# A change to a kernel

A Trainium2 kernel in Tile for eight cores. Each change is traced through the code before it is run; then its result is given, and at the end why.

## The inputs

From the reference program:

~~~python
kernel_name = 'mk_adj_ffn_d1_adj_r2_e1c5f3'
_drawn_inputs = setup_float32
def setup_float32(seed: int=0):
    np.random.seed(seed)
    _w = jnp.asarray
    def _rec_inputs():
        import jax
        import jax.numpy as jnp
        _gk = jax.random.key(0)
        x = -0.0002928 + 1 * jax.random.normal(jax.random.fold_in(_gk, 1), (4096, 256), jnp.float32)
        _w = (1.0 + jnp.arange(4096, dtype=jnp.float32)) ** (-0.5)
        _w = _w / _w.mean()
        _pij = jnp.clip(0.000976562 * _w[:, None] * _w[None, :], 0.0, 1.0)
        _a = jax.random.uniform(jax.random.fold_in(_gk, 2), (4096, 4096)) < _pij
        _a = jnp.logical_or(_a, jnp.eye(4096, dtype=bool))
        _af = _a.astype(jnp.float32)
        _af = _af * jax.random.uniform(jax.random.fold_in(_gk, 3), (4096, 4096), jnp.float32, 0.05, 1)
        adj = _af
        return (x, adj)
    x, adj = _rec_inputs()
    def _L0_gnn_setup():
        import jax, jax.numpy as jnp
        import numpy as np
        N = 4096
        IN_C = 256
        OUT_C = 256
        key = jax.random.key(0)
        k1, k2, k3 = jax.random.split(key, 3)
        x = jax.random.normal(k1, (N, IN_C), dtype=jnp.float32)
        adj = jax.random.uniform(k2, (N, N), dtype=jnp.float32)
        w = jax.random.uniform(k3, (IN_C, OUT_C), dtype=jnp.float32)
        return {'x': x, 'adj': adj, 'w': w}
    _L0_gnn_all = _L0_gnn_setup()
    _L0_gnn_in = {k: v for k, v in _L0_gnn_all.items() if k in ('w',)}
    del _L0_gnn_all
    def _L0_ffn_setup():
        import jax, jax.numpy as jnp
        import numpy as np
        B, S, H, E, K = (8, 2048, 256, 8, 2)
        key = jax.random.key(0)
        ks = jax.random.split(key, 7)
        s_h = 1.0 / np.sqrt(H)
        s_2h = 1.0 / np.sqrt(2 * H)
        return {'x': jax.random.normal(ks[0], (B, S, H), dtype=jnp.float32), 'gate_w': jax.random.uniform(ks[1], (H, E), minval=-s_h, maxval=s_h, dtype=jnp.float32), 'gate_b': jax.random.uniform(ks[2], (E,), minval=-s_h, maxval=s_h, dtype=jnp.float32), 'w1': jax.random.uniform(ks[3], (E, H, 2 * H), minval=-s_h, maxval=s_h, dtype=jnp.float32), 'b1': jax.random.uniform(ks[4], (E, 2 * H), minval=-s_h, maxval=s_h, dtype=jnp.float32), 'w2': jax.random.uniform(ks[5], (E, 2 * H, H), minval=-s_2h, maxval=s_2h, dtype=jnp.float32), 'b2': jax.random.uniform(ks[6], (E, H), minval=-s_2h, maxval=s_2h, dtype=jnp.float32)}
    _L0_ffn_all = _L0_ffn_setup()
    _L0_ffn_in = {k: v for k, v in _L0_ffn_all.items() if k in ('gate_w', 'gate_b', 'w1', 'b1', 'w2', 'b2')}
    del _L0_ffn_all
    return {'x': x, 'adj': adj, 'L0_gnn_w': _L0_gnn_in['w'], 'L0_ffn_gate_w': _L0_ffn_in['gate_w'], 'L0_ffn_gate_b': _L0_ffn_in['gate_b'], 'L0_ffn_w1': _L0_ffn_in['w1'], 'L0_ffn_b1': _L0_ffn_in['b1'], 'L0_ffn_w2': _L0_ffn_in['w2'], 'L0_ffn_b2': _L0_ffn_in['b2']}
def setup_float32(seed=0):
    import zlib
    import numpy as np
    out = dict(_drawn_inputs(seed))
    spreads = {}
    factors = {'L0_ffn_gate_b': 3.717, 'L0_ffn_b1': 8.0, 'L0_ffn_b2': 7.128}
    for name, (base, spread) in spreads.items():
        noise = np.random.default_rng([zlib.crc32(name.encode()), seed]).standard_normal(out[name].shape)
        drawn = base * np.exp(spread * noise) if base else spread * noise
        out[name] = jnp.asarray(drawn.astype(out[name].dtype))
    for name, factor in factors.items():
        out[name] = (out[name] * factor).astype(out[name].dtype)
    return out
def setup_inputs():
    return {k: jnp.asarray(v).astype(jnp.bfloat16) for k, v in setup_float32(0).items()}
~~~

## The kernel

This version passes the check below.

~~~python
from concourse import bass, mybir
from concourse.libnrt import (
    PhysicalAddress,
    get_dma_mask_from_physical,
    logical_to_physical_core_id,
)
from concourse.masks import make_identity, make_upper_triangular
F32 = mybir.dt.float32
BF = mybir.dt.bfloat16
U32 = mybir.dt.uint32
I32 = mybir.dt.int32
ACT = mybir.ActivationFunctionType
ALU = mybir.AluOpType
AX = mybir.AxisListType
NCORES = 8
P = 128
N = 4096
ROWS = N // NCORES
NT = ROWS // P
C = 256
E = 8
F = 512
NF = F // P
EPS = 1e-5
CAP = 64
ND = 1
def input_shard_spec():
    return {"adj": (("core_a", "core_b", "hbm"), None)}
def kernel(tc, ins, outs):
    nc = tc.nc
    x, adj, out = ins["x"], ins["adj"], outs[0]
    groups = [list(range(NCORES))]
    ET = mybir.EngineType
    with (
        tc.sbuf_pool(name="sb", bufs=1) as sb,
        tc.sbuf_pool(name="wk", bufs=2) as wk,
        tc.psum_pool(name="psa", bufs=4) as pa_,
        tc.psum_pool(name="psb", bufs=4) as pb_,
    ):
        nc.scalar.preload_act_table_set("natural_log_exp_and_others")
        HW = ROWS // 2
        TH = NT // 2
        xo = sb.tile([P, NT, C], BF, name="xo")
        identb = sb.tile([P, P], BF, name="identb")
        make_identity(nc, identb[:])
        identf = sb.tile([P, P], F32, name="identf")
        epsc = sb.tile([P, 1], F32, name="epsc")
        nc.vector.memset(epsc[:], EPS)
        CH = 1024
        NCH = N // CH
        nb = CH // P
        a = sb.tile([P, NT, N], BF, name="a")
        xa = sb.tile([P, NCORES, NT, C], BF, name="xa")
        xr = x.rearrange("(r t p) c -> p r t c", t=NT, p=P)
        wg = sb.tile([P, 2, C], BF, name="wg")
        gw = sb.tile([P, 2, E], BF, name="gw")
        gb = sb.tile([P, E], BF, name="gb")
        nc.gpsimd.memset(gb[:], 0.0)
        b1r = sb.tile([E * NF, P], BF, name="b1r")
        b2 = sb.tile([P, 2, C], BF, name="b2")
        nc.gpsimd.memset(b2[:], 0.0)
        w1 = sb.tile([P, E, 2, F], BF, name="w1")
        w2 = sb.tile([P, E, NF, C], BF, name="w2")
        def behind(load, ins_):
            if ins_ is not None:
                tc.add_manual_dep(
                    load.ins, ins_.ins.name,
                    mybir.DependencyInfo(mybir.DependencyClass.Sync, mybir.DependencyReason.DATA),
                    reason="keep the DMA queues short for the exchange",
                )
        def cuts(q):
            c = q % NCH
            n = 2 if q in (7, 15) else 1
            return [(c * CH + i * CH // n, c * CH + (i + 1) * CH // n) for i in range(n)]
        def load_a(q, after=None):
            t, c = divmod(q, NCH)
            for j0, j1 in cuts(q):
                behind(nc.sync.dma_start(out=a[:, t, j0:j1], in_=adj[t * P:(t + 1) * P, j0:j1]), after)
        def load_x(g, t, after=None, r0=0, r1=4):
            rs = slice(4 * g + r0, 4 * g + r1)
            behind(nc.sync.dma_start(out=xa[:, rs, t, :], in_=xr[:, rs, t, :]), after)
        def load_small(after):
            behind(nc.sync.dma_start(out=wg[:], in_=ins["L0_gnn_w"].rearrange("(k p) c -> p k c", p=P)), after)
            nc.sync.dma_start(out=gw[:], in_=ins["L0_ffn_gate_w"].rearrange("(k p) e -> p k e", p=P))
            nc.sync.dma_start(out=gb[0:1, :], in_=ins["L0_ffn_gate_b"].rearrange("(o e) -> o e", o=1))
            nc.sync.dma_start(out=b1r[:], in_=ins["L0_ffn_b1"].rearrange("e (f p) -> (e f) p", p=P))
            for i in range(2):
                nc.sync.dma_start(out=b2[i * E:(i + 1) * E, i, :], in_=ins["L0_ffn_b2"][:, :])
        def load_w():
            for g in range(4):
                nc.sync.dma_start(
                    out=w1[:, 2 * g:2 * g + 2, :, :],
                    in_=ins["L0_ffn_w1"][2 * g:2 * g + 2].rearrange("e (k p) f -> p e k f", p=P),
                )
                nc.sync.dma_start(
                    out=w2[:, 2 * g:2 * g + 2, :, :],
                    in_=ins["L0_ffn_w2"][2 * g:2 * g + 2].rearrange("e (k p) c -> p e k c", p=P),
                )
        mv = sb.tile([P, NT, 2], F32, name="mv")
        ve = sb.tile([P, NT], F32, name="ve")
        sts = sb.tile([P, NT, 6], F32, name="sts")
        def stats(hf):
            for t in range(hf * TH, (hf + 1) * TH):
                nc.vector.bn_stats(out=sts[:, t, :], in_=xo[:, t, :])
        def means(hf):
            for t in range(hf * TH, (hf + 1) * TH):
                nc.vector.bn_aggr(out=mv[:, t, :], in_=sts[:, t, :])
        def variances(hf):
            sl = slice(hf * TH, (hf + 1) * TH)
            nc.vector.tensor_scalar(out=ve[:, sl], in0=mv[:, sl, 1], scalar1=EPS, scalar2=None, op0=ALU.add)
        at = sb.tile([P, N // P, ROWS], BF, name="at")
        degp = sb.tile([P, NT, NCH + 1], F32, name="degp")
        nc.gpsimd.memset(degp[:], 0.0)
        deg = sb.tile([P, NT], F32, name="deg")
        dinv = sb.tile([P, NT], F32, name="dinv")
        sbo = sb.tile([P, 2, 2, TH], F32, name="sbo")
        yo = sb.tile([P, NT, C], BF, name="yo")
        y = sb.tile([P, N // P, C], BF, name="y")
        sgs = [sb.tile([P, NCORES, 2 * TH], F32, name=f"sg{hf}") for hf in range(2)]
        pts = {}
        def rowsum(q):
            t, c = divmod(q, NCH)
            for n, (j0, j1) in enumerate(cuts(q)):
                junk = wk.tile([P, CH], BF, name="junk")
                nc.vector.tensor_scalar(
                    out=junk[:, 0:j1 - j0], in0=a[:, t, j0:j1], scalar1=1.0, scalar2=0.0,
                    op0=ALU.mult, op1=ALU.add, accum_out=degp[:, t, c + n:c + n + 1],
                )
        def flip(q):
            t, c = divmod(q, NCH)
            pts[q] = pa_.tile([P, nb, P], BF, name="pt", tag="A")
            for k in range(nb):
                nc.tensor.transpose(pts[q][:, k, :], a[:, t, c * CH + k * P:c * CH + (k + 1) * P], identb[:])
        def flipped(q, part=0, parts=1):
            t, c = divmod(q, NCH)
            w = nb // parts
            k0 = part * w
            nc.scalar.activation(
                at[:, c * nb + k0:c * nb + k0 + w, t * P:(t + 1) * P], pts[q][:, k0:k0 + w, :], ACT.Copy
            )
        last = [None]
        def scales_a(hf):
            sl = slice(hf * TH, (hf + 1) * TH)
            nc.vector.tensor_reduce(out=deg[:, sl], in_=degp[:, sl, :], axis=AX.X, op=ALU.add)
            q = wk.tile([P, TH], F32, name="q")
            nc.vector.scalar_tensor_tensor(out=q[:], in0=deg[:, sl], scalar=1.0, in1=ve[:, sl], op0=ALU.add, op1=ALU.mult)
            lq = wk.tile([P, TH], F32, name="lq")
            last[0] = nc.scalar.activation(lq[:], q[:], ACT.Ln)
            nc.scalar.activation(sbo[:, hf, 0, :], lq[:], ACT.Exp, scale=-0.5)
            nc.vector.scalar_tensor_tensor(
                out=sbo[:, hf, 1, :], in0=mv[:, sl, 0], scalar=-1.0, in1=sbo[:, hf, 0, :], op0=ALU.mult, op1=ALU.mult
            )
        def scales_b(cc, hf):
            inc = cc.remote_dma_broadcast_einops(
                sgs[hf][:], sbo[:, hf, :, :].rearrange("p a t -> p (a t)"), remote_sem=cc.sems[hf], repeat="R p f -> S p R f"
            )
            return inc, last[0]
        def own(hf):
            sl = slice(hf * TH, (hf + 1) * TH)
            for tt in range(TH):
                t = hf * TH + tt
                nc.gpsimd.tensor_scalar(
                    out=yo[:, t, :], in0=xo[:, t, :], scalar1=sbo[:, hf, 0, tt:tt + 1], scalar2=sbo[:, hf, 1, tt:tt + 1],
                    op0=ALU.mult, op1=ALU.add,
                )
            ld = wk.tile([P, TH], F32, name="ld")
            nc.scalar.activation(ld[:], deg[:, sl], ACT.Ln, bias=1.0)
            nc.scalar.activation(dinv[:, sl], ld[:], ACT.Exp, scale=-0.5)
        def spread(hf):
            pass
        def scaled(hf, tt, r, eng):
            o, i = y[:, r * NT + hf * TH + tt, :], xa[:, r, hf * TH + tt, :]
            sc, bi = sgs[hf][:, r, tt:tt + 1], sgs[hf][:, r, TH + tt:TH + tt + 1]
            if eng is nc.scalar:
                nc.scalar.activation(o, i, ACT.Identity, scale=sc, bias=bi)
            else:
                eng.tensor_scalar(out=o, in0=i, scalar1=sc, scalar2=bi, op0=ALU.mult, op1=ALU.add)
        ac = [[pb_.tile([P, HW], F32, name=f"ac{half}{k}", tag="B") for k in range(2)] for half in range(2)]
        aggT = sb.tile([P, 2, ROWS], BF, name="aggT")
        JS = [(r, tt) for g in range(2) for tt in range(TH) for r in range(4 * g, 4 * g + 4)]
        def gnn(hf, half, w0, w1_, js):
            for r, tt in js:
                J = r * NT + hf * TH + tt
                for k in range(2):
                    nc.tensor.matmul(
                        ac[half][k][:, w0:w1_], lhsT=y[:, J, k * P:(k + 1) * P],
                        rhs=at[:, J, half * HW + w0:half * HW + w1_],
                        start=(hf == 0 and (r, tt) == JS[0] and w0 == 0),
                        stop=(hf == 1 and (r, tt) == JS[-1]),
                    )
        def gnn_own(half):
            for k in range(2):
                for t in range(half * TH, (half + 1) * TH):
                    nc.tensor.matmul(
                        ac[half][k][:, (t - half * TH) * P:(t - half * TH + 1) * P], lhsT=yo[:, t, k * P:(k + 1) * P], rhs=identb[:],
                        start=False, stop=False,
                    )
        def gnn_out(half):
            i0 = half * HW
            if half == 0:
                nc.vector.tensor_copy(aggT[:, 0, i0:i0 + HW], ac[half][0][:])
            else:
                nc.scalar.activation(aggT[:, 0, i0:i0 + HW], ac[half][0][:], ACT.Copy)
            nc.scalar.activation(aggT[:, 1, i0:i0 + HW], ac[half][1][:], ACT.Copy)
        xm1 = sb.tile([P, NT, C], F32, name="xm1")
        h = sb.tile([P, NT, C], F32, name="h")
        acc = sb.tile([P, NT, C], F32, name="acc")
        ob = sb.tile([P, NT, C], BF, name="ob")
        xnT = sb.tile([P, 2, ROWS], BF, name="xnT")
        wt = sb.tile([P, NT, E], F32, name="wt")
        iota8 = sb.tile([P, E], F32, name="iota8")
        xn = sb.tile([P, NT, C], BF, name="xn")
        upper = sb.tile([P, P], BF, name="upper")
        slots = sb.tile([P, CAP], BF, name="slots")
        HF = N // 2
        sel = a[:, 0, 0:HF].rearrange("p (t e s) -> p t e s", t=NT, e=E)
        selw = a[:, 0, HF:N].rearrange("p (t e s) -> p t e s", t=NT, e=E)
        back = a[:, 1, 0:HF].rearrange("p (g e s) -> p g e s", g=2, e=E)
        xg = a[:, 2, 0:N].rearrange("p (g k e i s) -> p g k e i s", g=2, k=2, e=E, i=2)
        ys = a[:, 3, 0:N].rearrange("p (g e c) -> p g e c", g=2, e=E)
        wT = sb.tile([P, 2, P], BF, name="wT")
        wb = sb.tile([P, 2, 2, E], BF, name="wb")
        peak = sb.tile([1, 2], F32, name="peak")
        over = sb.tile([1, 1], I32, name="over")
        ones = sb.tile([P, P], BF, name="ones")
        b1T = sb.tile([P, E * NF], F32, name="b1T")
        sent = [(0, 2), (2, 3), (3, 4)]
        gbufs = [sb.tile([P, NCORES - 1, t1 - t0, C], BF, name=f"gbuf{t0}") for t0, t1 in sent]
        zs, tmp = {}, {}
        def ep_z(p, pool, tag, split=False):
            for i in range(2):
                t = 2 * p + i
                if split or i == 0:
                    z = pool.tile([P, 1 if split else 2, C], F32, name="z", tag=tag)
                zs[t] = z[:, 0 if split else i, :]
                for k in range(2):
                    nc.tensor.matmul(
                        zs[t], lhsT=aggT[:, k, t * P:(t + 1) * P], rhs=wg[:, k, :], start=(k == 0), stop=(k == 1)
                    )
        def ep_x(t):
            ex = wk.tile([P, C], F32, name="ex")
            nc.scalar.activation(ex[:], zs[t], ACT.Exp, scale=dinv[:, t:t + 1])
            tmp["x", t] = ex
        def ep_m(t):
            ex = tmp.pop(("x", t))
            m = wk.tile([P, C], F32, name="m")
            nc.vector.scalar_tensor_tensor(
                out=m[:], in0=ex[:], scalar=1.0, in1=xm1[:, t, :], op0=ALU.min, op1=ALU.add
            )
            tmp[t] = m
        def ep_r(t):
            rl = wk.tile([P, C], F32, name="rl")
            nc.scalar.activation(rl[:], zs.pop(t), ACT.Relu, scale=dinv[:, t:t + 1])
            tmp["r", t] = rl
        def ep_add(t, eng):
            eng.tensor_add(h[:, t, :], tmp.pop(t)[:], tmp.pop(("r", t))[:])
        def ep_sum(t):
            st = wk.tile([P, 6], F32, name="st2")
            nc.vector.bn_stats(out=st[:], in_=h[:, t, :])
            tmp["st", t] = st
        def ep_mean(t):
            mv2 = wk.tile([P, 2], F32, name="mv2")
            nc.vector.bn_aggr(out=mv2[:], in_=tmp.pop(("st", t))[:])
            tmp[t] = mv2
        def ep_rs(t):
            mv2 = tmp[t]
            rs = wk.tile([P, 1], F32, name="rs")
            nc.scalar.activation(rs[:], mv2[:, 1:2], ACT.Ln, bias=epsc[:])
            rs2 = wk.tile([P, 1], F32, name="rs2")
            nc.scalar.activation(rs2[:], rs[:], ACT.Exp, scale=-0.5)
            tmp[t] = (mv2, rs2)
        def ep_n(t):
            mv2, rs2 = tmp.pop(t)
            nc.vector.tensor_scalar(
                out=xn[:, t, :], in0=h[:, t, :], scalar1=mv2[:, 0:1], scalar2=rs2[:], op0=ALU.subtract, op1=ALU.mult
            )
        def ep_t(t, pool, tag):
            px = pool.tile([P, 2, P], BF, name="px", tag=tag)
            for k in range(2):
                nc.tensor.transpose(px[:, k, :], xn[:, t, k * P:(k + 1) * P], identb[:])
            nc.vector.tensor_copy(xnT[:, :, t * P:(t + 1) * P], px[:])
        def gate_top(p, pool, tag):
            lg = pool.tile([P, 2, E], F32, name="lg", tag=tag)
            for i in range(2):
                t = 2 * p + i
                for k in range(2):
                    nc.tensor.matmul(
                        lg[:, i, :], lhsT=xnT[:, k, t * P:(t + 1) * P], rhs=gw[:, k, :], start=(k == 0), stop=False
                    )
                nc.tensor.matmul(lg[:, i, :], lhsT=upper[:], rhs=gb[:], start=False, stop=True)
            mx = wk.tile([P, 2, E], F32, name="mx")
            ix = wk.tile([P, 2, E], U32, name="ix")
            for i in range(2):
                nc.vector.max(mx[:, i, :], lg[:, i, :])
            for i in range(2):
                nc.vector.max_index(ix[:, i, :], mx[:, i, :], lg[:, i, :])
            ixf = wk.tile([P, 2, 2], F32, name="ixf")
            nc.vector.tensor_copy(ixf[:], ix[:, :, 0:2].rearrange("p n j -> p j n"))
            oh = wk.tile([P, 2, 2, E], F32, name="oh")
            nc.vector.tensor_tensor(
                out=oh[:].rearrange("p j n e -> p (j n) e"),
                in0=iota8[:].unsqueeze(1).to_broadcast([P, 4, E]),
                in1=ixf[:].rearrange("p j n -> p (j n)").unsqueeze(2).to_broadcast([P, 4, E]),
                op=ALU.is_equal,
            )
            mk = wk.tile([P, 2, E], BF, name="mk")
            nc.vector.tensor_add(mk[:], oh[:, 0, :, :], oh[:, 1, :, :])
            dm = wk.tile([P, 2], F32, name="dm")
            nc.vector.tensor_sub(dm[:], mx[:, :, 1], mx[:, :, 0])
            tmp["gate", p] = (dm, oh, mk)
        def gate_e(p):
            dm, oh, _ = tmp["gate", p]
            e2 = wk.tile([P, 2], F32, name="e2")
            nc.scalar.activation(e2[:], dm[:], ACT.Exp)
            tmp["exp", p] = e2
        def gate_p(p):
            p1 = wk.tile([P, 2], F32, name="p1")
            nc.vector.tensor_scalar(out=p1[:], in0=tmp["exp", p][:], scalar1=1.0, scalar2=None, op0=ALU.add)
            tmp["p1", p] = p1
        def gate_r(p):
            gg = wk.tile([P, 2, 2], F32, name="gg")
            nc.vector.reciprocal(gg[:, 0, :], tmp.pop(("p1", p))[:])
            tmp["soft", p] = (tmp["exp", p], gg, tmp["gate", p][1])
        def gate_w(p):
            e2, gg, oh = tmp["soft", p]
            nc.gpsimd.tensor_mul(gg[:, 1, :], gg[:, 0, :], e2[:])
            nc.gpsimd.tensor_tensor(
                out=oh[:].rearrange("p j n e -> p (j n) e"), in0=oh[:].rearrange("p j n e -> p (j n) e"),
                in1=gg[:].rearrange("p j n -> p (j n)").unsqueeze(2).to_broadcast([P, 4, E]),
                op=ALU.mult,
            )
            nc.gpsimd.tensor_add(wt[:, 2 * p:2 * p + 2, :], oh[:, 0, :, :], oh[:, 1, :, :])
            nc.gpsimd.tensor_add(wb[:, p, :, :], oh[:, 0, :, :], oh[:, 1, :, :])
        def gate_b(p, pool, tag):
            wp = pool.tile([2 * E, P], BF, name="wp", tag=tag)
            nc.tensor.transpose(wp[:], wb[:, p, :, :].rearrange("p n e -> p (n e)"), identb[:])
            nc.vector.tensor_copy(wT[0:2 * E, p, :], wp[:])
        def rank(p, pool, tag):
            mk = tmp["gate", p][2]
            rk = pool.tile([P, 2, 2, E], F32, name="rk", tag=tag)
            nc.tensor.matmul(rk[:, 0, :, :], lhsT=upper[:], rhs=mk[:], start=True, stop=True)
            nc.tensor.matmul(rk[:, 1, :, :], lhsT=ones[:], rhs=mk[:], start=True, stop=True)
            r1 = wk.tile([P, 2, E], BF, name="r1")
            nc.vector.tensor_tensor(out=r1[:], in0=rk[:, 0, :, :], in1=mk[:], op=ALU.mult)
            tmp["rank", p] = r1
            tmp["count", p] = rk
        def highest(p):
            nc.vector.tensor_reduce(
                out=peak[:, p:p + 1], in_=tmp["count", p][0:1, 1, :, :].rearrange("p n e -> p (n e)"), axis=AX.X, op=ALU.max
            )
        def low(p):
            return ND if p == 0 else 0
        def halves(p):
            return ((low(p), E // 2), (E // 2, E))
        def select(p, g):
            r1 = tmp["rank", p]
            e0, e1 = halves(p)[g]
            nc.vector.tensor_tensor(
                out=sel[:, 2 * p:2 * p + 2, e0:e1, :],
                in0=slots[:].unsqueeze(1).unsqueeze(1).to_broadcast([P, 2, e1 - e0, CAP]),
                in1=r1[:, :, e0:e1].unsqueeze(3).to_broadcast([P, 2, e1 - e0, CAP]),
                op=ALU.is_equal,
            )
        def weigh(p, i):
            e0 = low(p)
            nc.gpsimd.tensor_tensor(
                out=selw[:, 2 * p + i, e0:, :], in0=sel[:, 2 * p + i, e0:, :],
                in1=wt[:, 2 * p + i, e0:].unsqueeze(2).to_broadcast([P, E - e0, CAP]),
                op=ALU.mult,
            )
        def pick(p, g, k, eng, pool, tag):
            e0, e1 = halves(p)[g]
            if pool is not None:
                gp = pool.tile([P, 2, e1 - e0, CAP], F32, name="gp", tag=tag)
            else:
                gp = banks[2 * g + k][:, 0:2 * (e1 - e0) * CAP].rearrange("p (i e s) -> p i e s", i=2, s=CAP)
            for i in range(2):
                nc.tensor.matmul(
                    gp[:, i, :, :].rearrange("p e s -> p (e s)"), lhsT=xn[:, 2 * p + i, k * P:(k + 1) * P],
                    rhs=sel[:, 2 * p + i, e0:e1, :].rearrange("p e s -> p (e s)"), start=True, stop=True,
                )
            dst = xg[:, p, k, e0:e1, :, :].rearrange("p e i s -> p i e s")
            def picked():
                if eng is nc.scalar:
                    nc.scalar.activation(dst, gp[:], ACT.Copy)
                else:
                    nc.vector.tensor_copy(dst, gp[:])
            return picked
        def turn(p, pool, tag):
            e0 = low(p)
            bk = pool.tile([P, E, P], BF, name="bk", tag=tag)
            for e in range(e0, E):
                for i in range(2):
                    nc.tensor.transpose(bk[i * CAP:(i + 1) * CAP, e, :], selw[:, 2 * p + i, e, :], identb[:])
            nc.scalar.activation(back[:, p, e0:, :], bk[:, e0:, :], ACT.Copy)
        hTs = {}
        banks = []
        def up(p, e, both=True):
            hT = wk.tile([P, NF, P], BF, name="hT")
            hTs["s", p, e] = hT
            if not banks:
                banks.extend(pa_.tile([P, 4 * P], F32, name=f"bank{f}", tag="A") for f in range(NF))
            for f in range(NF):
                hp = banks[f][:, (e % 2) * P:(e % 2 + 1) * P]
                for k in range(2):
                    nc.tensor.matmul(
                        hp, lhsT=w1[:, e, k, f * P:(f + 1) * P],
                        rhs=xg[:, p, k, e, :, :].rearrange("p i s -> p (i s)"),
                        start=(k == 0), stop=(k == 1),
                    )
                bias = b1T[:, e * NF + f:e * NF + f + 1]
                if f == 3 and both and (p == 1 or e < E - 1):
                    nc.vector.tensor_scalar(out=hT[:, f, :], in0=hp, scalar1=bias, scalar2=0.0, op0=ALU.add, op1=ALU.max)
                else:
                    nc.scalar.activation(hT[:, f, :], hp, ACT.Relu, bias=bias)
        def down(p, e, between=None):
            hT = hTs.pop(("s", p, e))
            yp = pb_.tile([P, C], F32, name="yp", tag="B")
            for f in range(NF):
                if between and f == NF // 2:
                    between()
                nc.tensor.matmul(yp[:], lhsT=hT[:, f, :], rhs=w2[:, e, f, :], start=(f == 0), stop=(f == NF - 1))
            nc.vector.tensor_copy(ys[:, p, e, :], yp[:])
        def combine(p, es, bias, dst, src):
            sums = [pb_.tile([P, C], F32, name=f"sum{i}", tag="B") for i in range(2)]
            if bias:
                for i in range(2):
                    nc.tensor.matmul(sums[i][:], lhsT=wT[:, p, :], rhs=b2[:, i, :], start=True, stop=False)
            for e in es:
                for i in range(2):
                    rows = slice(i * CAP, (i + 1) * CAP)
                    nc.tensor.matmul(
                        sums[i][:], lhsT=back[rows, p, e, :], rhs=ys[rows, p, e, :],
                        start=(not bias and e == es[0]), stop=(e == es[-1]),
                    )
            for i in range(2):
                t = 2 * p + i
                nc.vector.tensor_tensor(out=dst[:, t, :], in0=sums[i][:], in1=src[:, t, :], op=ALU.add)
        def dense_up(ts, e, between=None):
            i0, w = ts[0] * P, len(ts) * P
            hT = wk.tile([P, NF, w], BF, name="hD", tag=f"hD{w}")
            hTs[ts[0], e] = hT
            for f in range(NF):
                if between and f == NF // 2:
                    between()
                hp = banks[f][:, 0:w] if banks else pa_.tile([P, w], F32, name="hp", tag="A")[:]
                for k in range(2):
                    nc.tensor.matmul(
                        hp, lhsT=w1[:, e, k, f * P:(f + 1) * P], rhs=xnT[:, k, i0:i0 + w],
                        start=(k == 0), stop=(k == 1),
                    )
                nc.scalar.activation(hT[:, f, :], hp, ACT.Relu, bias=b1T[:, e * NF + f:e * NF + f + 1])
        def dense_mm(ts, e, fs=range(NF), yps=None):
            hT = hTs[ts[0], e]
            if yps is None:
                yps = [pb_.tile([P, C], F32, name="yp", tag="B") for _ in ts]
            for n in range(len(ts)):
                for f in fs:
                    nc.tensor.matmul(
                        yps[n][:], lhsT=hT[:, f, n * P:(n + 1) * P], rhs=w2[:, e, f, :],
                        start=(f == 0), stop=(f == NF - 1),
                    )
            return yps
        def dense_add(ts, e, dst, src, yps):
            for t, yp in zip(ts, yps):
                nc.vector.scalar_tensor_tensor(
                    out=dst[:, t, :], in0=yp[:], scalar=wt[:, t, e:e + 1], in1=src[:, t, :],
                    op0=ALU.mult, op1=ALU.add,
                )
        ORD = {ET.PE, ET.Activation, ET.DVE, ET.Pool, ET.SP}
        with (
            tc.collective(replica_groups=groups, shared_outs=[v[:] for v in sgs], sems=2) as cc,
            tc.manual_schedule(engines=ORD),
        ):
            def load_own(hf):
                nc.sync.dma_start(
                    out=xo[:, hf * TH:(hf + 1) * TH, :],
                    in_=x[bass.ds(pid_s * ROWS + hf * HW, HW), :].rearrange("(t p) c -> p t c", p=P),
                )
            for q in range(4):
                load_a(q)
            pid_s = nc.sync.partition_id()
            load_own(0)
            for q in range(4, 10):
                load_a(q)
            load_x(0, 0)
            load_x(0, 1, r1=2)
            def warm(n):
                for _ in range(n):
                    nc.tensor.matmul(ac[1][1][:], lhsT=identb[:], rhs=a[:, 0, 0:HW], start=True, stop=True)
            for q in range(4):
                rowsum(q)
                flip(q)
                if q > 0:
                    flipped(q - 1)
                if q == 0:
                    nc.vector.tensor_copy(identf[:], identb[:])
            stats(0)
            for q in (4, 5):
                rowsum(q)
                flip(q)
                flipped(q - 1)
                if q == 4:
                    means(0)
                else:
                    variances(0)
            rowsum(6)
            flip(6)
            rowsum(7)
            flip(7)
            flipped(5)
            scales_a(0)
            flipped(6)
            flip(8)
            inc0, gate0 = scales_b(cc, 0)
            load_x(0, 1, after=gate0, r0=2)
            load_x(1, 0)
            load_x(1, 1)
            load_own(1)
            for q in range(10, 16):
                load_a(q)
            for g in range(2):
                for t in range(TH, NT):
                    load_x(g, t)
            flipped(7)
            flipped(8)
            flip(9)
            flipped(9)
            own(0)
            rowsum(8)
            warm(4)
            cc.wait_inc(cc.sems[0], inc0, acquire=[sgs[0][:]])
            spread(0)
            warm(3)
            def first(n0, n1):
                for n in range(n0, n1):
                    r, tt = JS[n]
                    scaled(0, tt, r, nc.gpsimd if n % 3 == 2 else nc.vector)
                    gnn(0, 0, 0, HW, JS[n:n + 1])
            def cross(c, w0=0, w1_=HW):
                gnn(0, 1, w0, w1_, [(r, tt) for r in (2 * c, 2 * c + 1) for tt in range(TH)])
            def early():
                cross(0, 0, P)
            first(0, 13)
            flip(10)
            flipped(10)
            first(13, 16)
            rowsum(9)
            stats(1)
            rowsum(10)
            means(1)
            flip(11)
            flipped(11)
            gnn_own(0)
            rowsum(11)
            variances(1)
            flip(12)
            flipped(12)
            rowsum(12)
            early()
            for q in (13, 14):
                rowsum(q)
                flip(q)
            flipped(13)
            rowsum(15)
            flipped(14, 0, 2)
            scales_a(1)
            cross(0, P)
            flipped(14, 1, 2)
            inc1, gate1 = scales_b(cc, 1)
            flip(15)
            flipped(15)
            load_small(gate1)
            load_w()
            own(1)
            cross(1)
            cc.wait_inc(cc.sems[1], inc1, acquire=[sgs[1][:]])
            spread(1)
            cross(2)
            for n, (r, tt) in enumerate(JS):
                scaled(1, tt, r, nc.vector)
            nc.gpsimd.tensor_scalar(out=xm1[:], in0=xo[:], scalar1=-1.0, scalar2=None, op0=ALU.add)
            for e in range(E):
                nc.gpsimd.memset(iota8[:, e:e + 1], float(e))
            nc.gpsimd.memset(ones[:], 1.0)
            nc.gpsimd.iota(slots[:], pattern=[[1, CAP]], base=1, channel_multiplier=0, allow_small_or_imprecise_dtypes=True)
            make_upper_triangular(nc, upper[:])
            nc.gpsimd.memset(wT[:], 0.0)
            for gbuf in gbufs:
                nc.gpsimd.memset(gbuf[:], 0.0)
            gnn(1, 0, 0, HW, JS)
            gnn_out(0)
            gnn_own(1)
            gnn(1, 1, 0, HW, JS[0:1])
            ep_z(0, pa_, "A", split=True)
            for t in range(2):
                ep_x(t)
                ep_m(t)
            cross(3)
            ep_r(0)
            ep_add(0, nc.vector)
            ep_r(1)
            ep_sum(0)
            ep_mean(0)
            ep_rs(0)
            ep_add(1, nc.vector)
            ep_sum(1)
            ep_mean(1)
            ep_rs(1)
            ep_n(0)
            ep_n(1)
            gnn(1, 1, 0, HW, JS[1:11])
            b1p = pa_.tile([P, E * NF], BF, name="b1p", tag="A")
            nc.tensor.transpose(b1p[:], b1r[:], identb[0:E * NF, 0:E * NF])
            ep_t(0, pa_, "A")
            nc.scalar.activation(b1T[:], b1p[:], ACT.Copy)
            gnn(1, 1, 0, HW, JS[11:13])
            ep_t(1, pa_, "A")
            gnn(1, 1, 0, HW, JS[13:15])
            gate_top(0, pa_, "A")
            gnn(1, 1, 0, HW, JS[15:16])
            gnn_out(1)
        outr = out.rearrange("(r t p) c -> p r t c", t=NT, p=P)
        B = (pb_, "B")
        A = (pa_, "A")
        pairs = [[0, 1], [2, 3]]
        MO = {ET.PE, ET.Activation, ET.DVE}
        NEAR = 4
        def gather(ns):
            for arm in tc.SwitchCoreId([ET.Pool], n=128):
                rank = arm.logical % NCORES
                base = arm.logical - rank
                dst_phys = logical_to_physical_core_id(base, arm.node_id_4)
                if rank == 0:
                    cc.wait_entry_barrier(synchronizes=[gbufs[n][:] for n in ns])
                    for n in ns:
                        for g, (r0, r1) in enumerate(((1, NEAR), (NEAR, NCORES))):
                            total = 0
                            for r in range(r0, r1):
                                src = logical_to_physical_core_id(base + r, arm.node_id_4)
                                total += bin(get_dma_mask_from_physical(src, dst_phys)).count("1")
                            cc.wait_inc(cc.sems[2 * n + g], total, acquire=[gbufs[n][:, r0 - 1:r1 - 1, :, :]])
                else:
                    pa = PhysicalAddress.from_phys(dst_phys, node_id=arm.node_id_4)
                    for n in ns:
                        t0, t1 = sent[n]
                        cc.remote_dma(
                            gbufs[n][:, rank - 1, :, :],
                            ob[:, t0:t1, :],
                            remote_sem=cc.sems[2 * n + (rank >= NEAR)],
                            pid=pa.pnc,
                            routing_id=pa.rid,
                            dma_engine_mask=get_dma_mask_from_physical(arm.pa.phys, dst_phys),
                        )
        def store(ns):
            with tc.If(pid_s == 0):
                for n in ns:
                    t0, t1 = sent[n]
                    nc.sync.dma_start(out=outr[:, 0, t0:t1, :], in_=ob[:, t0:t1, :])
                for n in ns:
                    for r0, r1 in ((1, NEAR), (NEAR, NCORES)):
                        t0, t1 = sent[n]
                        for t in range(t0, t1):
                            nc.sync.dma_start(out=outr[:, r0:r1, t, :], in_=gbufs[n][:, r0 - 1:r1 - 1, t - t0, :])
        with tc.collective(replica_groups=groups, shared_outs=[g[:] for g in gbufs], sems=2 * len(sent)) as cc:
            MP = MO | {ET.Pool}
            with tc.manual_schedule(engines=MP):
                for e in range(ND):
                    dense_up(pairs[0], e, lambda: gate_e(0))
                rank(0, *B)
                ep_z(1, *B)
                select(0, 0)
                highest(0)
                gate_p(0)
                late = dense_mm(pairs[0], 0, range(2))
                select(0, 1)
                for t in (2, 3):
                    ep_x(t)
                for k in range(2):
                    pick(0, 0, k, (nc.vector, nc.scalar)[k], *A)()
                gate_r(0)
                ep_r(2)
                dense_mm(pairs[0], 0, (2, 3), late)
                picked = pick(0, 1, 0, nc.vector, *B)
                gate_w(0)
                ep_m(2)
                picked()
                ep_add(2, nc.gpsimd)
                up(0, ND)
                ep_r(3)
                ep_m(3)
                dense_add([0], 0, acc, h, late[0:1])
                ep_add(3, nc.gpsimd)
                ep_sum(2)
                def peaks():
                    pk = wk.tile([1, 1], F32, name="pk")
                    nc.vector.tensor_tensor(out=pk[:], in0=peak[:, 0:1], in1=peak[:, 1:2], op=ALU.max)
                    nc.vector.tensor_copy(over[:], pk[:])
                def picks(g, engs):
                    return [pick(1, g, k, engs[k], *((None, None) if g == 0 else B)) for k in range(2)]
                side = [
                    lambda: (ep_mean(2), dense_add([1], 0, acc, h, late[1:2]), pick(0, 1, 1, nc.scalar, *B)()),
                    lambda: (ep_rs(2), ep_sum(3)),
                    lambda: (ep_mean(3), ep_n(2), weigh(0, 0), weigh(0, 1)),
                    lambda: ep_rs(3),
                    lambda: (ep_t(2, *B), ep_n(3)),
                    None,
                    lambda: ep_t(3, *B),
                    lambda: gate_top(1, *B),
                    lambda: (turn(0, *B), gate_b(0, *B)),
                    lambda: (highest(1), select(1, 1), peaks()),
                ]
                def aside():
                    if side:
                        job = side.pop(0)
                        if job:
                            job()
                for e in range(ND, E - 1):
                    up(0, e + 1)
                    aside()
                    down(0, e, (lambda: (rank(1, *B), select(1, 0))) if e == E - 3 else None)
                    aside()
                for picked in picks(0, (nc.scalar, nc.scalar)):
                    picked()
                down(0, E - 1)
                late = picks(1, (nc.scalar, nc.vector))
                up(1, 0, both=False)
                most = nc.values_load(over[:], engines=(ET.PE, ET.Activation, ET.DVE), min_val=0, max_val=P)
            def crowded(p):
                base = acc if p == 0 else h
                with tc.If(most > CAP):
                    with tc.manual_schedule(engines=MO):
                        nc.vector.memset(a[:, 1, p * E * P:(p + 1) * E * P], 0.0)
                        for e in range(low(p), E):
                            dense_up(pairs[p], e)
                            dense_add(pairs[p], e, base, base, dense_mm(pairs[p], e))
            crowded(0)
            with tc.manual_schedule(engines=MO):
                for picked in late:
                    picked()
                gate_e(1)
                gate_p(1)
                gate_r(1)
                gate_w(1)
                weigh(1, 0)
                weigh(1, 1)
                combine(0, range(ND, E), True, ob, acc)
                for e in range(4):
                    up(1, e + 1)
                    down(1, e)
                    if e == 1:
                        turn(1, *B)
                    if e == 2:
                        gate_b(1, *B)
            gather([0])
            store([0])
            crowded(1)
            with tc.manual_schedule(engines=MO):
                for e in range(4, E):
                    if e + 1 < E:
                        up(1, e + 1)
                    down(1, e)
                    if e == 6:
                        combine(1, range(6), True, h, h)
                combine(1, range(6, E), False, ob, h)
            gather([1, 2])
            store([1, 2])
~~~

## The check

Each version is built for the chip and then run in the instruction-level simulator with its race detector on. The run must end, and the outputs must be finite and agree with the reference within bounds. A version can fail by a data race, a semaphore race, a deadlock, NaN or inf, wrong values, a read of memory that it has not written, or a refusal by the build. The simulator fills memory that was never written with NaN and refuses most reads of bytes that still belong to an earlier tile. Tile gives a tile its slot at its first write; tiles of one tag take their slots in the order in which the code first writes them, while other ready work may be reordered; a deadlock over slots is found when the kernel is built. The race detector takes semaphore waits and drains, with what follows from them, as order. Queue order serves between TensorE's matmuls and transposes, except in the row-tile case below; on another engine it does not order a compute instruction's write after an earlier compute instruction's read, whatever the distance. It also counts as data races, when nothing orders them, two engines on one PSUM bank and 32-partition quadrant, reads included; two matmuls from different row tiles of one tiling mode into one bank and quadrant; and two Pool instructions in which different Q7 cores both read or both write the same 16 partitions, the cores being counted from each operand's start partition. A wait on an engine's compute instruction covers its earlier compute instructions. Most reads of SBUF or PSUM bytes last written under another tensor's name are refused, padding included.

## Change 1, to the kernel above

~~~diff
--- before.py
+++ after.py
@@ -382,17 +382,19 @@
             dst = xg[:, p, k, e0:e1, :, :].rearrange("p e i s -> p i e s")
             def picked():
                 if eng is nc.scalar:
-                    nc.scalar.activation(dst, gp[:], ACT.Copy)
-                else:
-                    nc.vector.tensor_copy(dst, gp[:])
+                    return nc.scalar.activation(dst, gp[:], ACT.Copy)
+                return nc.vector.tensor_copy(dst, gp[:])
             return picked
-        def turn(p, pool, tag):
-            e0 = low(p)
-            bk = pool.tile([P, E, P], BF, name="bk", tag=tag)
-            for e in range(e0, E):
+        def turn(p, g, eng, pool, tag):
+            e0, e1 = halves(p)[g]
+            bk = pool.tile([P, e1 - e0, P], BF, name="bk", tag=tag)
+            for e in range(e0, e1):
                 for i in range(2):
-                    nc.tensor.transpose(bk[i * CAP:(i + 1) * CAP, e, :], selw[:, 2 * p + i, e, :], identb[:])
-            nc.scalar.activation(back[:, p, e0:, :], bk[:, e0:, :], ACT.Copy)
+                    nc.tensor.transpose(bk[i * CAP:(i + 1) * CAP, e - e0, :], selw[:, 2 * p + i, e, :], identb[:])
+            if eng is nc.scalar:
+                nc.scalar.activation(back[:, p, e0:e1, :], bk[:], ACT.Copy)
+            else:
+                nc.vector.tensor_copy(back[:, p, e0:e1, :], bk[:])
         hTs = {}
         banks = []
         def up(p, e, both=True):
@@ -425,7 +427,7 @@
             sums = [pb_.tile([P, C], F32, name=f"sum{i}", tag="B") for i in range(2)]
             if bias:
                 for i in range(2):
-                    nc.tensor.matmul(sums[i][:], lhsT=wT[:, p, :], rhs=b2[:, i, :], start=True, stop=False)
+                    begun = nc.tensor.matmul(sums[i][:], lhsT=wT[:, p, :], rhs=b2[:, i, :], start=True, stop=False)
             for e in es:
                 for i in range(2):
                     rows = slice(i * CAP, (i + 1) * CAP)
@@ -436,6 +438,7 @@
             for i in range(2):
                 t = 2 * p + i
                 nc.vector.tensor_tensor(out=dst[:, t, :], in0=sums[i][:], in1=src[:, t, :], op=ALU.add)
+            return begun
         def dense_up(ts, e, between=None):
             i0, w = ts[0] * P, len(ts) * P
             hT = wk.tile([P, NF, w], BF, name="hD", tag=f"hD{w}")
@@ -707,7 +710,7 @@
                     None,
                     lambda: ep_t(3, *B),
                     lambda: gate_top(1, *B),
-                    lambda: (turn(0, *B), gate_b(0, *B)),
+                    lambda: (turn(0, 0, nc.scalar, *B), turn(0, 1, nc.scalar, *B), gate_b(0, *B)),
                     lambda: (highest(1), select(1, 1), peaks()),
                 ]
                 def aside():
@@ -723,7 +726,6 @@
                 for picked in picks(0, (nc.scalar, nc.scalar)):
                     picked()
                 down(0, E - 1)
-                late = picks(1, (nc.scalar, nc.vector))
                 up(1, 0, both=False)
                 most = nc.values_load(over[:], engines=(ET.PE, ET.Activation, ET.DVE), min_val=0, max_val=P)
             def crowded(p):
@@ -736,22 +738,28 @@
                             dense_add(pairs[p], e, base, base, dense_mm(pairs[p], e))
             crowded(0)
             with tc.manual_schedule(engines=MO):
-                for picked in late:
-                    picked()
                 gate_e(1)
                 gate_p(1)
                 gate_r(1)
                 gate_w(1)
                 weigh(1, 0)
                 weigh(1, 1)
-                combine(0, range(ND, E), True, ob, acc)
+                begun = combine(0, range(ND, E), True, ob, acc)
+                for picked in picks(1, (nc.scalar, nc.vector)):
+                    tc.add_manual_dep(
+                        picked().ins, begun.ins.name,
+                        mybir.DependencyInfo(mybir.DependencyClass.Sync, mybir.DependencyReason.DATA),
+                        reason="keep the branch short",
+                    )
                 for e in range(4):
                     up(1, e + 1)
                     down(1, e)
                     if e == 1:
-                        turn(1, *B)
+                        gate_b(1, *B)
                     if e == 2:
-                        gate_b(1, *B)
+                        turn(1, 0, nc.vector, *B)
+                    if e == 3:
+                        turn(1, 1, nc.vector, *B)
             gather([0])
             store([0])
             crowded(1)
@@ -760,8 +768,6 @@
                     if e + 1 < E:
                         up(1, e + 1)
                     down(1, e)
-                    if e == 6:
-                        combine(1, range(6), True, h, h)
-                combine(1, range(6, E), False, ob, h)
+                combine(1, range(E), True, ob, h)
             gather([1, 2])
             store([1, 2])
~~~

### Trace

1. The diff, hunk by hunk.
- `picked()` now returns its copy instruction.
- `turn` takes `(p, g, eng, pool, tag)`; its `bk` becomes `[P, e1 - e0, P]` BF in tag B, with local index `e - e0`. The copy to `back[:, p, e0:e1, :]` is on ACT or DVE.
- `combine` keeps its last bias matmul in `begun` and returns it.
- Job 8 of `side` makes two `turn` calls (three tag-B tiles with `gate_b`, formerly two).
- `late = picks(1, ...)` leaves the first block. It is issued after `combine(0, ...)` in the second block, with a manual dependency on `begun`.
- `gate_b(1)` moves to e == 1, `turn(1, 0)` to e == 2, `turn(1, 1)` to e == 3, the copies on DVE.
- The two partial `combine(1, ...)` calls become `combine(1, range(E), True, ob, h)`.

2. `turn` shapes. For p=0: `halves(0)` is ((1,4),(4,8)), so `bk` holds 3 x 128 x 2 = 768 bytes, then 1024. For p=1 both are 1024 bytes. Each fits a 2 KiB bank. First trip (p=0, g=0, e=1): `bk[0:64, 0, :]`, then `bk[64:128, 0, :]`, from `selw[:, i, 1, :]` of shape [128, 64]; last trip e=3 has index 2. Both partition halves of every column are written, so the copy of `bk[:]` meets no unwritten byte. The transposes contract over 128 partitions, so there is only one row tile; the halves are column tiles on TensorE. The innermost run is 128 two-byte elements, even and aligned, which is the form in which the Trainium skill's PSUM page has every element land at its own address.

3. Is `back` complete? Its e extent is 8 and s extent 128. Experts 1..3 and 4..7 for p=0, and 0..3 and 4..7 for p=1, match `combine(0, range(1, 8))` and `combine(1, range(8))`. `weigh` covers `low(p):`, so `selw` is written for each expert read. A DVE copy from bf16 PSUM to SBUF is legal for that engine.

4. Can `begun` be unbound? It is assigned only under `if bias:`. The remaining calls both pass True, and the sole False call was removed. `late` in job 0's lambda is looked up at e=1 and still means the `dense_mm` list. Names close.

5. Tag B around job 8, four slots. The loop e=1..6 pops two jobs per trip, so at e=4 come px (job 6), yp of down(0,4), and lg (job 7). At e=5 come bk0, bk1, wp, yp of down(0,5), then rk inside `between`. Does rk close a cycle? It takes bk0's slot, freed by the ACT copy of `turn(0, 0)`. That copy follows up(0,6)'s activations on ACT and needs only transposes issued earlier on PE. wp takes the slot of down(0,4)'s yp, whose DVE copy precedes `gate_top`'s DVE work. yp of down(0,5) takes lg's slot, freed after `max_index`, which is ahead of wp's copy on DVE. rk lives until `highest(1)` in job 9, where later tiles have three other slots. Every wait points to earlier work.

6. The moved picks. `pick(1, 1, k, ...)` makes gp `[P, 2, 4, 64]` F32 = 2048 bytes, one bank. It reads `sel[:, 2:4, 4:8, :]`, written by `select(1, 1)` in job 9, and `xn[:, 2:4]`, written by `ep_n(2)` and `ep_n(3)`. Could `crowded(0)` destroy these? Its memset covers `a[:, 1, 0:1024]`; sel is in row 0 of `a`, xg in row 2. No overlap. up(1,0), still before the branch, reads expert 0 only, which `picks(0)` fills. The first reader of expert 4 is up(1,4), issued at e=3, after the moved copies; Tile tracks that dependency through `a`.

7. Tag B in the second block. sum0, sum1, gp0, gp1 fill four slots. `yp` of down(1,0) takes sum0's, freed by the DVE add of `combine(0)`. DVE order is gate_p, gate_r, add, add, the gp1 copy, then up's f==3 result and yp's copy; ACT order is gate_e, the gp0 copy, then up's activations. PE issues combine, the four pick matmuls, up(1,1), down(1,0). The two adds wait only on combine's matmuls, the copies only on picks. Next: yp, wp (e=1), yp, bk (e=2), yp, bk (e=3), each freed by a DVE copy issued with its own producer. No tile is held across a later allocation of the same tag in a closed loop.

8. Does the manual dependency reverse something? `behind(load, ins_)` fixes the argument order: the first argument waits for the second. Here the gp copies wait for the bias matmul of sums[1]. PE issued that matmul before the pick matmuls, which these copies wait for anyway. It adds no backward edge. `begun` itself needs `wT`, from `gate_b(0)` in job 8.

9. Pool work. `gate_w(1)` and `weigh(1, ·)` need only `gate_r(1)` and sel; PE's `gate_b(1)` waits on wb and `turn(1, ·)` on selw. DVE copies of wp and bk wait on those PE transposes, and Pool waits on nothing later on DVE. `gather([0])` comes after in Pool's order.

10. The crowded path for p=1. `memset` of `a[:, 1, 1024:2048]` must come after the last `turn` copy, or `back` would be refilled. `turn(1, 1)` at e=3 is the last write of the second block, and `crowded(1)` follows. On that path h gains the dense terms, back is zero, and combine adds only the bias through `wT`: the same total as before. On the uncrowded path the old form gave h + bias + experts 0..5, then + 6..7; the new sum over eight experts in PSUM equals it apart from fp32 rounding.

11. The final `combine`. sums[0] takes the bias matmul over 128 rows, `start=True`, then eight matmuls from rows 0..63, the last with `stop`; sums[1] likewise from rows 64..127. Each bank sees a single 64-row tile position, plus the full-height bias, which is not another row tile of the same mode. `wT` was zeroed in the opening block and 16 rows of p=1 written at e=1. `ys[:, 1, 7, :]` comes from down(1,7), issued just before. The write to `ob[:, 2:4]` misses `ob[:, 0:2]`, which `gather([0])` may still be sending.

12. No fault followed from any step. The riskiest new access is up(1,4)'s read of xg expert 4, now filled after the branch; the line `for picked in picks(1, (nc.scalar, nc.vector)):`, before the `up(1, e + 1)` loop, closes it. Next is the tag-B pressure of three tiles in job 8, closed by the copies in `turn`. The forecast is a correct run.

Verdict before the run: it passes the check (chance of passing: 90 in 100).

### Result

The version passed the check.

## Why change 1 passed

A near version deadlocked:

~~~text
concourse.bass_interp.DeadlockException: Deadlock detected!
Tile yp_1086 (needed by I-1069, BassTileConditionalBlock from kernel.py::734) is waiting for a slot of tag 'B' of pool 'psb' (bufs=4); only 2 of that tag's slots are held (by gp_1037, gp_1040), but this control-flow block can't start until as many are free as its body uses.
If the tiles on a line above must be live at the same time, raise bufs= for their tag or give some of them another tag.
Core 0, ins I-1265, InstMatmult from kernel.py::430 deadlocked waiting for instruction I-1242, InstMatmult from kernel.py::462 to start in instruction I-1265
[cut]
~~~

From that version to this one:

~~~diff
--- before.py
+++ after.py
@@ -727,5 +727,4 @@
                     picked()
                 down(0, E - 1)
-                late = picks(1, (nc.scalar, nc.vector))
                 up(1, 0, both=False)
                 most = nc.values_load(over[:], engines=(ET.PE, ET.Activation, ET.DVE), min_val=0, max_val=P)
@@ -747,5 +746,5 @@
                 weigh(1, 1)
                 begun = combine(0, range(ND, E), True, ob, acc)
-                for picked in late:
+                for picked in picks(1, (nc.scalar, nc.vector)):
                     tc.add_manual_dep(
                         picked().ins, begun.ins.name,
~~~

The near version broke at tag B around `crowded(0)`. The rule comes from the message: a control-flow block "can't start until as many are free as its body uses". The body calls `dense_mm`, which takes two tag-B `yp` tiles per expert for seven experts, likely asking for all four slots of `psb`.

In the near version `late = picks(1, (nc.scalar, nc.vector))` stood before the branch, so `gp_1037` and `gp_1040` held two slots. Their copies carried the manual edge to `begun`, the bias matmul of `combine(0, ...)`, written after the branch. The message closes the ring: the conditional block waits for slots, and one `InstMatmult` (line 430, by the diff's line numbers the bias matmul of `combine`) waits for another (line 462, `dense_mm`'s matmul, inside the block). Which edge ties those two is not printed. Tile found this at build, so no program existed.

This version writes `for picked in picks(1, (nc.scalar, nc.vector)):` after `combine`. The `gp` tiles are first written behind the branch and hold no slot when it starts, and `begun` is an earlier PE matmul.

The kernel before the change also had `late` ahead of the branch and passed. Its copies had no edge to anything behind the branch, so they could likely be scheduled ahead of the block and free the slots.

On a chip. No chip run of this version is shown, and a pass in the simulator leaves that open.

The trace in hindsight. Step 8 decided most: the copies wait for a matmul that PE issues before the pick matmuls, hence "no backward edge". Step 7 recounts correctly: sum0, sum1, gp0, gp1 fill four slots. One clause of step 7 is false: the `gp` copies wait not "only on picks" but also on `begun`, through the manual edge that step 8 then weighs. 

The gap is in steps 6 and 7. Step 6 tests the moved picks against `crowded(0)` for overwritten bytes only, and the trace never counts the tag-B slots that the conditional block needs to start. Step 12 names the right line but for the xg data, not the slots.

Step 9's "comes after in Pool's order" is a guess, since `MO` omits Pool. The pass settles the slot doubts of steps 5 and 7, since a deadlock over slots is found when the kernel is built.

To carry over. When a copy that frees a PSUM tile gains a dependency on an instruction behind a Tile `If` whose body takes new tiles of the same tag, check that the tile is first written behind that `If` too, or that enough slots of the tag (`bufs=`) are left without it, since the block starts only with as many slots of the tag free as the new tiles of its body use.
